# A change to a kernel

A Trainium2 kernel in raw Bass. Each change is traced through the code before it is run; then its result is given, and at the end why.

## The inputs

From the reference program:

~~~python
kernel_name = 'mk_adaln_d1_jaxref_r8_4a8789'
_drawn_inputs = setup_inputs
def setup_inputs(seed: int=0):
    np.random.seed(seed)
    _w = jnp.asarray
    def _L0_attn_setup():
        import jax, jax.numpy as jnp
        import numpy as np
        N_HEAD = 16
        key = jax.random.key(seed)
        k1, k2, k3 = jax.random.split(key, 3)
        B, T, C = (4, 256, 256)
        x = jax.random.normal(k1, (B, T, C), dtype=jnp.float32)
        w_attn = jax.random.normal(k2, (C, 3 * C), dtype=jnp.float32) * (1.0 / np.sqrt(C))
        b_attn = jnp.zeros((3 * C,), dtype=jnp.float32)
        w_proj = jax.random.normal(k3, (C, C), dtype=jnp.float32) * (1.0 / np.sqrt(C))
        b_proj = jnp.zeros((C,), dtype=jnp.float32)
        return {'x': x, 'w_attn': w_attn, 'b_attn': b_attn, 'w_proj': w_proj, 'b_proj': b_proj}
    _L0_attn_in = _L0_attn_setup()
    def _L0_ffn_setup():
        import jax, jax.numpy as jnp
        import numpy as np
        GROUP_SIZE = 64
        def ternary_quant(w_fp32, g=GROUP_SIZE):
            w = w_fp32.astype(jnp.bfloat16)
            w_g = w.reshape(-1, g)
            scale = jnp.clip(jnp.mean(jnp.abs(w_g), axis=-1, keepdims=True), 1e-08, None)
            q = jnp.clip(jnp.round(w_g / scale), -1, 1)
            w_hat = (q * scale).reshape(w.shape)
            return w + jax.lax.stop_gradient(w_hat - w)
        def rms_norm(x):
            eps = jnp.finfo(x.dtype).eps.astype(jnp.float32)
            xf = x.astype(jnp.float32)
            inv = jax.lax.rsqrt(jnp.mean(xf * xf, axis=-1, keepdims=True) + eps)
            return (xf * inv).astype(x.dtype)
        key = jax.random.key(seed)
        k1, k2, k3 = jax.random.split(key, 3)
        B, S, D = (2, 256, 256)
        H = 4 * D
        x = jax.random.normal(k1, (B, S, D), dtype=jnp.float32).astype(jnp.bfloat16)
        w_gate_up = jax.random.normal(k2, (2 * H, D), dtype=jnp.float32) * 0.02
        w_proj = jax.random.normal(k3, (D, H), dtype=jnp.float32) * 0.02
        return {'x': x, 'w_gate_up': w_gate_up, 'w_proj': w_proj}
    _L0_ffn_in = _L0_ffn_setup()
    _L0_c = _w((lambda *s: np.random.randn(*s).astype(np.float32) * 0.05)(4, 256))
    _L0_wmod = _w((lambda *s: np.random.randn(*s).astype(np.float32) * 0.05)(256, 6 * 256) * 256 ** (-0.5))
    _d = {'L0_attn_x': _L0_attn_in['x'], 'L0_attn_w_attn': _L0_attn_in['w_attn'], 'L0_attn_b_attn': _L0_attn_in['b_attn'], 'L0_attn_w_proj': _L0_attn_in['w_proj'], 'L0_attn_b_proj': _L0_attn_in['b_proj'], 'L0_ffn_w_gate_up': _L0_ffn_in['w_gate_up'], 'L0_ffn_w_proj': _L0_ffn_in['w_proj'], 'L0_c': _L0_c, 'L0_wmod': _L0_wmod}
    _x0 = _d['L0_attn_x']
    _d['L0_attn_x'] = jax.random.normal(jax.random.fold_in(jax.random.key(seed), 1), (4, 256, 256), dtype=_x0.dtype)
    del _x0
    return _d
def setup_inputs(seed=0):
    import zlib
    import numpy as np
    out = dict(_drawn_inputs(seed))
    spreads = {'L0_attn_b_attn': (0.0, 0.293), 'L0_attn_b_proj': (0.0, 0.303)}
    factors = {}
    for name, (base, spread) in spreads.items():
        noise = np.random.default_rng([zlib.crc32(name.encode()), seed]).standard_normal(out[name].shape)
        drawn = base * np.exp(spread * noise) if base else spread * noise
        out[name] = jnp.asarray(drawn.astype(out[name].dtype))
    for name, factor in factors.items():
        out[name] = (out[name] * factor).astype(out[name].dtype)
    return out
~~~

## The kernel

This version passes the check below. Parts that the changes do not touch are left out, as marked.

~~~python
from contextlib import ExitStack
import concourse.bass as bass
from concourse import mybir
F32 = mybir.dt.float32
F32R = mybir.dt.float32r
BF16 = mybir.dt.bfloat16
U16 = mybir.dt.uint16
ALU = mybir.AluOpType
ACT = mybir.ActivationFunctionType
AX = mybir.AxisListType
P = 128
BANK = 512
H = 16
LN_EPS = 1e-5
RMS_EPS = 2.0 ** -23
GROUP = 64
MASKED = -1e30
TERMS = [(0, 0), (0, 1), (0, 2), (1, 0), (1, 1), (2, 0)]
SHIFT_PARTS = 2
NU = H // 2
NRING = 3
NX = 2
QCH = 3
def plan(B, HT):
    ok = lambda b: 0 <= b < B
    steps = [("modT",), ("trA", 0), ("modc", 0), ("qk", 0), ("v", 0), ("trA", 1), ("qk", 1), ("grow",), ("modc", 1),
             ("v", 1)]
    steps += [("m", 0, u) for u in range(NU)] + [("maxT", 0), ("trA", 2), ("qk", 2)]
    for i in range(B):
        last = i == B - 1
        for u in range(NU):
            steps.append(("st", i, u))
            if ok(i + 1):
                steps.append(("m", i + 1, u))
            if u == 0 and i >= 1 and ok(i + 2):
                steps.append(("qk", i + 2))
            if u == 2 and ok(i - 2):
                steps += [("down", i - 2), ("ss", i - 2)]
            if u == 5 - last:
                steps.append(("pv", i, 0))
            if u == 1 + 3 * last and ok(i - 1):
                steps.append(("tr2", i - 1))
            if u in (3, 4) and i == 1:
                steps += [("wT", 2 * u - 2), ("wT", 2 * u - 1)]
        gu = [("gu", i - 1, u) for u in range(HT // 2)] if i >= 1 else [None] * 4
        steps += [gu[0], ("pv", i, 1)]
        if ok(i + 2):
            steps.append(("v", i + 2))
        steps.append(gu[1])
        if ok(i + 1):
            steps.append(("maxT", i + 1))
        if i == 0:
            steps += [("wT", n) for n in range(4)]
        steps.append(("wo", i))
        if ok(i + 3):
            steps.append(("trA", i + 3))
        steps += [gu[2], gu[3]]
        if i == 1:
            steps += [("wT", n) for n in range(8, 12)]
    steps += [("down", B - 2), ("ss", B - 2), ("tr2", B - 1)]
    steps += [("gu", B - 1, u) for u in range(HT // 2)] + [("down", B - 1), ("ss", B - 1)]
    return [s for s in steps if s]
def number(steps, kinds):
    return {s: n for n, s in enumerate(s for s in steps if s[0] in kinds)}
def adaln_block(nc, x, w_attn, b_attn, w_proj, b_proj, w_gate_up, w_down, c, wmod, out):
    B, T, C = x.shape
    D = C // H
    CT = C // P
    QB = T // P
    HID = w_down.shape[1]
    HT = HID // P
    GT = 2 * HT
    GU = HT // 2
    UW = 2 * 3 * P
    SCALE = float(D) ** -0.5
    KS = len(TERMS) * D
    KX = KS + SHIFT_PARTS
    NQ = GT * C + CT * HID
    QW = NQ // QCH
    QG = QW // GROUP
    STEPS = plan(B, HT)
    RING = number(STEPS, ("qk", "st", "m", "gu"))
    BANKS = number(STEPS, ("modT", "modc", "grow", "trA", "v", "pv", "wo", "down", "ss", "tr2", "maxT", "wT"))
    scratch = nc.dram_tensor("qk_parts", (2, 3, 2, C, T), BF16, kind="Internal").ap()
    gate_scratch = nc.dram_tensor("gates", (B, 2 * C), F32, kind="Internal").ap()
    ctx = ExitStack()
    with ctx:
        def sb(name, shape, dt=F32):
            return ctx.enter_context(nc.sbuf_tensor(name, shape, dt))
        def sem(name):
            return ctx.enter_context(nc.semaphore(name))
# ... lines 92 to 112 left out
        onescol = sb("onescol", [P, 1])
# ... lines 114 to 138 left out
        ms = sb("ms", [P, QB])
        rinv = sb("rinv", [P, QB])
        ob = sb("ob", [P, QB, C])
        with ExitStack() as start:
            def early(name, shape, dt=F32):
                return start.enter_context(nc.sbuf_tensor(name, shape, dt))
# ... lines 145 to 152 left out
        hsq = sb("hsq", [P, HT, T])
        hp = sb("hp", [P, 2, HT, T], F32R)
        h2p = sb("h2p", [P, 2, CT, T], F32R)
        qst.append(sb("qst1", [KX, H, T], BF16))
        U = [ctx.enter_context(nc.psum_tensor(f"U{i}", [P, 2, BANK], F32)) for i in range(NRING)]
        X = [ctx.enter_context(nc.psum_tensor(f"X{i}", [P, BANK], F32)) for i in range(NX)]
# ... lines 159 to 170 left out
        csil_ready, grow_ready = sem("csil_ready"), sem("grow_ready")
        wb_ready, wmask_ready, wsign_ready, wmag_ready, what_ready, wq_ready = (
            sem(n) for n in ("wb_ready", "wmask_ready", "wsign_ready", "wmag_ready", "what_ready", "wq_ready"))
        dve_step, pool_step = sem("dve_step"), sem("pool_step")
        var_ready, rstd_ready, xn_ready = sem("var_ready"), sem("rstd_ready"), sem("xn_ready")
        stack_in = [sem(f"stack_in{i}") for i in range(2)]
        qkhi_ready, wmin_ready, sum_ready = sem("qkhi_ready"), sem("wmin_ready"), sem("sum_ready")
        part_ready, parts_out, shift_ready, shift_in = (
            sem(n) for n in ("part_ready", "parts_out", "shift_ready", "shift_in"))
        xn2_var, rstd2_ready, xr_ready, x1_ready, xn2_ready, h2lo_ready = (
            sem(n) for n in ("xn2_var", "rstd2_ready", "xr_ready", "x1_ready", "xn2_ready", "h2lo_ready"))
        silu_ready, hhi_ready, hlo_ready, sq_ready, rinv_ready, out_ready, out_sent = (
            sem(n) for n in ("silu_ready", "hhi_ready", "hlo_ready", "sq_ready", "rinv_ready",
                             "out_ready", "out_sent"))
        def ring(*step):
            return U[RING[step] % NRING]
        def bank(*step):
            return X[BANKS[step] % NX]
        def frees(*step):
            if step in RING:
                return ring_free[RING[step] % NRING]
            return bank_free[BANKS[step] % NX]
        def filled(eng, *step):
            if step in RING:
                eng.wait_ge(ring_full, RING[step] + 1)
            else:
                eng.wait_ge(bank_full, BANKS[step] + 1)
        def read(eng, *step):
            if step in RING:
                eng.wait_ge(frees(*step), RING[step] // NRING + 1)
            else:
                eng.wait_ge(frees(*step), BANKS[step] // NX + 1)
        block = ctx.enter_context(nc.Block())
        @block.sync
        def _(sp):
            def load_x(b):
                sp.dma_start(xs[:, b, :, :], x[b].rearrange("(q p) c -> p q c", p=P)).then_inc(x_in[b], 16)
            def load_ternary(i):
                src = (w_gate_up[i * QW // C * P:(i + 1) * QW // C * P, :] if i < QCH - 1 else w_down)
                sp.dma_start(wraw[:, i * QW:(i + 1) * QW].rearrange("p (t n) -> p t n", n=C if i < QCH - 1 else HID),
                             src.rearrange("(t p) n -> p t n", p=P)).then_inc(wraw_in[i], 16)
# ... lines 212 to 246 left out
            def send_shift(b):
                read(sp, "maxT", b)
                for i in range(SHIFT_PARTS):
                    sp.dma_start(qst[b % 2][KS + i:KS + i + 1, :, :], mparts[:, i, :]).then_inc(shift_in, 16)
            def send_out(b):
                sp.wait_ge(out_ready, b + 1)
                sp.dma_start(out[b].rearrange("(q p) c -> p q c", p=P), ob[:, :, :]).then_inc(out_sent, 16)
# ... lines 254 to 281 left out
        def _(pool):
# ... lines 283 to 293 left out
            for a in range(2):
                nc.gpsimd.memset(onesz[:, a, D * a:D * a + D], 1.0).then_inc(const_ready, 1)
            nc.gpsimd.memset(onescol[:, :], 1.0).then_inc(const_ready, 1)
            nc.gpsimd.memset(expo[:, :], -0.5).then_inc(const_ready, 1)
            pool.wait_ge(const_ready, 8)
            def rsqrt(ready, count, out_, in_, done):
                pool.wait_ge(ready, count)
                nc.gpsimd.tensor_tensor(out_[:, :], in_[:, :], expo[:, :], ALU.pow).then_inc(done, 1)
            def residual(b):
                if b == 0:
                    pool.wait_ge(bpr_in, 16)
                    pool.wait_ge(gate_in, 16)
                if b >= 1:
                    pool.wait_ge(x1_ready, b)
                nc.gpsimd.tensor_tensor(gbp[:, :], gate[:, b, 0, :], bpr[:, :], ALU.mult).then_inc(pool_step, 1)
                pool.wait_ge(pool_step, b + 1)
                for q in range(QB):
                    nc.gpsimd.tensor_tensor(xr[:, q, :], xs[:, b, q, :], gbp[:, :], ALU.add).then_inc(xr_ready, 1)
            def scaled(i):
                mask = wmask[:, i * QW:(i + 1) * QW].rearrange("p (g n) -> p g n", n=GROUP)
                pool.wait_ge(wmask_ready, i + 1)
                nc.gpsimd.tensor_tensor(mask, mask, wscale[:, i * QG:(i + 1) * QG].unsqueeze(2).to_broadcast([P, QG, GROUP]),
                                        ALU.mult).then_inc(wmag_ready, 1)
            def hidden_low(b, u):
                n = GU * b + u
                pool.wait_ge(hhi_ready, n + 1)
                nc.gpsimd.tensor_tensor(hp[:, 1, 2 * u:2 * u + 2, :], hb[:, 2 * u:2 * u + 2, :],
                                        hp[:, 0, 2 * u:2 * u + 2, :].bitcast(F32), ALU.subtract).then_inc(hlo_ready, 1)
            def less_weights(i):
                cols = slice(i * QW, (i + 1) * QW)
                pool.wait_ge(what_ready, i + 1)
                nc.gpsimd.tensor_tensor(wmask[:, cols], wmask[:, cols], wb[:, cols], ALU.subtract)\
                    .then_inc(wmin_ready, 1)
            def square_sum(b, u):
                n = GU * b + u
                pool.wait_ge(sq_ready, n + 1)
                if u >= 2:
                    pool.wait_ge(sum_ready, GU * b + u - 1)
                if u >= 1:
                    nc.gpsimd.tensor_tensor(hsq[:, 0:2, :], hsq[:, 0:2, :], hsq[:, 2 * u:2 * u + 2, :],
                                            ALU.add).then_inc(sum_ready, 1)
                if u == GU - 1:
                    pool.wait_ge(sum_ready, GU * b + u)
                    nc.gpsimd.tensor_tensor(hsq[:, 0, :], hsq[:, 0, :], hsq[:, 1, :], ALU.add).then_inc(sum_ready, 1)
            def inverse_rms(b):
                read(pool, "ss", b)
                nc.gpsimd.tensor_tensor(rinv[:, :], ms[:, :], expo[:, :], ALU.pow).then_inc(rinv_ready, 1)
            def rsqrt1(b):
                rsqrt(var_ready, b + 1, rstd, vareps, rstd_ready)
            def rsqrt2(b):
                rsqrt(xn2_var, b + 1, rstd, vareps, rstd2_ready)
            rsqrt1(0)
            pool.wait_ge(rstd_ready, 1)
            nc.gpsimd.memset(kst[0][KS:KX, :, :], 1.0).then_inc(ones_ready, 1)
            pool.wait_ge(ones_ready, 1)
            rsqrt1(1)
            for i in range(2):
                nc.gpsimd.memset(vz[i][:, :, :, :], 0.0).then_inc(vz_zero, 1)
            pool.wait_ge(rstd_ready, 2)
            pool.wait_ge(vz_zero, 2)
            nc.gpsimd.memset(kst[1][KS:KX, :, :], 1.0).then_inc(ones_ready, 1)
            pool.wait_ge(ones_ready, 2)
            rsqrt1(2)
            scaled(0)
            for i in range(B):
                if i == 1:
                    scaled(2)
                    less_weights(1)
                if i >= 2:
                    inverse_rms(i - 2)
                if i + 3 < B:
                    rsqrt1(i + 3)
                residual(i)
                if i == 0:
                    less_weights(0)
                    scaled(1)
                if i == 1:
                    less_weights(2)
                if i >= 1:
                    for u in range(GU // 2):
                        hidden_low(i - 1, u)
                        square_sum(i - 1, u)
                rsqrt2(i)
                if i >= 1:
                    for u in range(GU // 2, GU):
                        hidden_low(i - 1, u)
                        square_sum(i - 1, u)
            inverse_rms(B - 2)
            for u in range(GU - 1):
                square_sum(B - 1, u)
            inverse_rms(B - 1)
        @block.scalar
        def _(act):
            act.dma_start(c_sb[:, :], c).then_inc(c_in, 16)
            act.dma_start(bqk_rows[:, :], b_attn[0:2 * C].rearrange("(s n) -> s n", s=2)).then_inc(bqk_in, 16)
# ... lines 389 to 392 left out
            def by_channel(dst, src, done):
                nc.scalar.activation(dst.rearrange("p (d h) -> p d h", h=H), src.rearrange("p (h d) -> p d h", d=D),
                                     ACT.Copy).then_inc(done, 1)
# ... lines 396 to 401 left out
            def modulated(step, b, scale, shift, outs):
                filled(act, step, b)
                for t in range(CT):
                    for o in outs:
                        last = nc.scalar.activation(o[:, t, :], bank(step, b)[:, t * T:(t + 1) * T], ACT.Identity,
                                                    scale=modc[:, scale + t, b:b + 1], bias=modc[:, shift + t, b:b + 1])
                last.then_inc(frees(step, b), 1)
            def modulated1(b):
                if b == 0:
                    read(act, "modc", 0)
                else:
                    filled(act, "v", b - 1)
                modulated("trA", b, 2, 0, (hT,))
            def modulated2(b):
                read(act, "modc", 1)
                if b >= 1:
                    filled(act, "gu", b - 1, GU - 1)
                modulated("tr2", b, 6, 4, (h2, h2p[:, 0, :, :]))
            def qk(b):
                filled(act, "qk", b)
                if b == 0:
                    read(act, "modT")
                if b >= 1:
                    act.wait_ge(part_ready, 6 * b)
                    act.wait_ge(parts_out, 16 * 3 * b)
                for t in range(2 * CT):
                    nc.scalar.activation(qkp[:, 0, t, :], ring("qk", b)[:, t // CT, (t % CT) * T:(t % CT + 1) * T],
                                         ACT.Identity, bias=bqk[:, t % CT, t // CT:t // CT + 1]).then_inc(qkhi_ready, 1)
            def probabilities(b, u):
                filled(act, "st", b, u)
                if b >= 1:
                    filled(act, "pv", b - 1, u // (NU // CT))
                nc.scalar.activation(probs[:, u, :], ring("st", b, u)[:, :, :].rearrange("p a n -> p (a n)")[:, 0:UW],
                                     ACT.Exp, scale=SCALE).then_inc(frees("st", b, u), 1)
            def silu(b, u):
                filled(act, "gu", b, u)
                n = GU * b + u
                if n >= 2:
                    read(act, "gu", *divmod(n - 2, GU))
                nc.scalar.activation(sg[:, u % 2, :], ring("gu", b, u)[:, 0, :], ACT.Silu).then_inc(silu_ready, 1)
            def hidden_high(b, u):
                read(act, "gu", b, u)
                if b >= 1:
                    filled(act, "ss", b - 1)
                hs = slice(2 * u, 2 * u + 2)
                nc.scalar.activation(hp[:, 0, hs, :], hb[:, hs, :], ACT.Copy).then_inc(hhi_ready, 1)
                nc.scalar.activation(hsq[:, hs, :], hb[:, hs, :], ACT.Square).then_inc(sq_ready, 1)
            def cast_weights(i):
                cols = slice(i * QW, (i + 1) * QW)
                act.wait_ge(wraw_in[i], 16)
                nc.scalar.activation(wb[:, cols], wraw[:, cols], ACT.Copy).then_inc(wb_ready, 1)
            def weight_signs(i):
                cols = slice(i * QW, (i + 1) * QW)
                act.wait_ge(wb_ready, i + 1)
                nc.scalar.activation(wsign[:, cols], wb[:, cols], ACT.Sign).then_inc(wsign_ready, 1)
            def weights(n):
                filled(act, "wT", n)
                src = bank("wT", n)[:, 0:BANK // 2].bitcast(BF16)
                if n < 8:
                    g, t = divmod(n, CT)
                    dst = wguT[:, t, g * BANK:(g + 1) * BANK]
                else:
                    dst = wdnT[:, 2 * (n - 8):2 * (n - 8) + 2, :]
                    src = src.rearrange("p (a n) -> p a n", n=C)
                nc.scalar.activation(dst, src, ACT.Copy).then_inc(frees("wT", n), 1)
            modulated1(0)
            qk(0)
# ... lines 469 to 477 left out
            for i in range(B):
                for u in range(NU):
                    probabilities(i, u)
                    if u == 0 and i >= 1 and i + 2 < B:
                        qk(i + 2)
                    if u == 1 + 3 * (i == B - 1) and i >= 1:
                        modulated2(i - 1)
                    if u in (3, 4) and i == 1:
                        weights(2 * u - 2)
                        weights(2 * u - 1)
                if i == 0:
                    for n in range(4):
                        weights(n)
                if i + 3 < B:
                    modulated1(i + 3)
                if i >= 1:
                    silu(i - 1, 0)
                    for u in range(1, GU):
                        silu(i - 1, u)
                        hidden_high(i - 1, u - 1)
                    hidden_high(i - 1, GU - 1)
                if i == 1:
                    for n in range(8, 12):
                        weights(n)
            modulated2(B - 1)
            silu(B - 1, 0)
            for u in range(1, GU):
                silu(B - 1, u)
                hidden_high(B - 1, u - 1)
            hidden_high(B - 1, GU - 1)
        @block.vector
        def _(dve):
            steps = [0]
            def link(*instructions):
                for ins in instructions:
                    ins.then_inc(dve_step, 1)
                steps[0] += len(instructions)
                dve.wait_ge(dve_step, steps[0])
            def moments(src, ready):
                link(*[nc.vector.bn_stats(bnst[:, q, :], src[:, q, :]) for q in range(QB)])
                link(*[nc.vector.bn_aggr(stat[:, q, :], bnst[:, q, :]) for q in range(QB)])
                nc.vector.tensor_scalar_add(vareps[:, :], stat[:, :, 1], LN_EPS).then_inc(ready, 1)
            def normalized(src, n, rsq, done):
                dve.wait_ge(rsq, n)
                for q in range(QB):
                    nc.vector.tensor_scalar(xn[:, q, :], src[:, q, :], stat[:, q, 0:1], rstd[:, q:q + 1],
                                            ALU.subtract, ALU.mult).then_inc(done, 1)
            def csil_columns():
                filled(dve, "modT")
                nc.vector.tensor_copy(bqk[:, :, :], bank("modT")[:, CT * B:CT * B + 2 * CT].rearrange("p (t s) -> p t s", s=2))
                nc.vector.tensor_copy(csT[:, :, :], bank("modT")[:, 0:CT * B].rearrange("p (t b) -> p t b", b=B))\
                    .then_inc(frees("modT"), 1)
            def modulation(n):
                filled(dve, "modc", n)
                part = bank("modc", n)[:, 0:4 * B].rearrange("p (j b) -> p j b", b=B)
                nc.vector.tensor_copy(modc[:, 4 * n:4 * n + 2, :], part[:, 0:2, :])
                nc.vector.tensor_scalar_add(modc[:, 4 * n + 2:4 * n + 4, :], part[:, 2:4, :], 1.0)\
                    .then_inc(frees("modc", n), 1)
            def gates():
                filled(dve, "grow")
                raw = bank("grow")[0:B, :]
                sgn, mag, res = grow[:, 0, :], grow[:, 1, :], grow[:, 2, :]
                link(nc.vector.tensor_scalar(sgn, raw, 0.0, 2.0, ALU.is_ge, ALU.mult))
                nc.vector.scalar_tensor_tensor(mag, sgn, -1.0, raw, ALU.add, ALU.mult).then_inc(frees("grow"), 1)
                read(dve, "grow")
                link(nc.vector.tensor_scalar_max(mag, mag, 0.25))
                nc.vector.scalar_tensor_tensor(res, sgn, -1.0, mag, ALU.add, ALU.mult).then_inc(grow_ready, 1)
            def magnitudes(i):
                cols = slice(i * QW, (i + 1) * QW)
                gs = slice(i * QG, (i + 1) * QG)
                mag = wmask[:, cols].rearrange("p (g n) -> p g n", n=GROUP)
                dve.wait_ge(wb_ready, i + 1)
                link(nc.vector.tensor_scalar(wmask[:, cols].bitcast(U16), wb[:, cols].bitcast(U16), 0x7FFF, None,
                                             ALU.bitwise_and))
                link(nc.vector.tensor_reduce(wabs[:, gs], mag, axis=AX.X, op=ALU.add))
                link(nc.vector.tensor_scalar_mul(wmean[:, gs], wabs[:, gs], 1.0 / GROUP))
                link(nc.vector.tensor_scalar_max(wscale[:, gs], wmean[:, gs], 1e-8))
                link(nc.vector.tensor_scalar_mul(wthr[:, gs], wscale[:, gs], 257.0 / 512.0))
            def threshold(i):
                mag = wmask[:, i * QW:(i + 1) * QW].rearrange("p (g n) -> p g n", n=GROUP)
                thr = wthr[:, i * QG:(i + 1) * QG]
                nc.vector.tensor_tensor(mag, mag, thr.unsqueeze(2).to_broadcast([P, QG, GROUP]),
                                        ALU.is_gt).then_inc(wmask_ready, 1)
            def signed(i):
                w = wmask[:, i * QW:(i + 1) * QW]
                dve.wait_ge(wsign_ready, i + 1)
                dve.wait_ge(wmag_ready, i + 1)
                nc.vector.tensor_tensor(w, w, wsign[:, i * QW:(i + 1) * QW], ALU.mult).then_inc(what_ready, 1)
            def plus_weights(i):
                w = wmask[:, i * QW:(i + 1) * QW]
                dve.wait_ge(wmin_ready, i + 1)
                nc.vector.tensor_tensor(w, w, wb[:, i * QW:(i + 1) * QW], ALU.add).then_inc(wq_ready, 1)
            def layernorm1(b):
                dve.wait_ge(x_in[b], 16)
                if b >= 1:
                    filled(dve, "trA", b - 1)
                if b >= 4:
                    filled(dve, "tr2", b - 4)
                moments(xs[:, b, :, :], var_ready)
                normalized(xs[:, b, :, :], b + 1, rstd_ready, xn_ready)
# ... lines 578 to 593 left out
            def part(b, n):
                if n == 0:
                    filled(dve, "qk", b)
                    for t in range(2 * CT):
                        dve.wait_ge(qkhi_ready, 2 * CT * b + CT * (t // CT + 1))
                        ins = nc.vector.scalar_tensor_tensor(
                            qk32[:, t, :], ring("qk", b)[:, t // CT, (t % CT) * T:(t % CT + 1) * T],
                            bqk[:, t % CT, t // CT:t // CT + 1], qkp[:, 0, t, :], ALU.add, ALU.subtract)
                        ins.then_inc(part_ready if t < 2 * CT - 1 else frees("qk", b), 1)
                elif n == 1:
                    read(dve, "qk", b)
                    dve.wait_ge(part_ready, 6 * b + 3)
                    nc.vector.tensor_copy(qkp[:, 1, :, :], qk32[:, :, :]).then_inc(part_ready, 2)
                else:
                    dve.wait_ge(part_ready, 6 * b + 5)
                    nc.vector.tensor_tensor(qkp[:, 2, :, :], qk32[:, :, :], qkp[:, 1, :, :], ALU.subtract)\
                        .then_inc(part_ready, 1)
            def maxima(b, u):
                filled(dve, "m", b, u)
                if b >= 1 and u == 0:
                    filled(dve, "maxT", b - 1)
                r = ring("m", b, u)
                nc.vector.tensor_reduce(nmax[:, 1, 2 * u:2 * u + 2], r[:, 0, :].rearrange("p (h n) -> p h n", n=T),
                                        axis=AX.X, op=ALU.max, negate=True)
                nc.vector.tensor_reduce(nmax[:, 0, 2 * u:2 * u + 2], r[:, 1, 0:2 * P].rearrange("p (h n) -> p h n", n=P),
                                        axis=AX.X, op=ALU.max, negate=True).then_inc(frees("m", b, u), 1)
            def shifts(b):
                filled(dve, "maxT", b)
                if b >= 1:
                    dve.wait_ge(shift_in, 16 * SHIFT_PARTS * b)
                m = bank("maxT", b)[0:H, 0:T]
                nc.vector.tensor_copy(mparts[:, 0, :], m).then_inc(shift_ready, 1)
                dve.wait_ge(shift_ready, b + 1)
                nc.vector.tensor_tensor(mparts[:, 1, :], m, mparts[:, 0, :], ALU.subtract).then_inc(frees("maxT", b), 1)
            def y(b, t):
                filled(dve, "pv", b, t)
                if b >= 1 and t == 0:
                    filled(dve, "wo", b - 1)
                link(nc.vector.reciprocal(rden[:, :], bank("pv", b, t)[:, T:2 * T]))
                nc.vector.tensor_tensor(yT[:, t, :], bank("pv", b, t)[:, 0:T], rden[:, :], ALU.mult)\
                    .then_inc(frees("pv", b, t), 1)
                read(dve, "pv", b, t)
            def add_attention(b):
                dve.wait_ge(gate_in, 16)
                filled(dve, "wo", b)
                last = [nc.vector.tensor_tensor(att[:, q, :], bank("wo", b)[:, q * C:(q + 1) * C], gate[:, b, 0, :],
                                                ALU.mult) for q in range(QB)][-1]
                last.then_inc(frees("wo", b), 1)
                read(dve, "wo", b)
                dve.wait_ge(xr_ready, QB * (b + 1))
                nc.vector.tensor_tensor(x1[b % 2][:, :, :], att[:, :, :], xr[:, :, :], ALU.add).then_inc(x1_ready, 1)
            def moments2(b):
                dve.wait_ge(x1_ready, b + 1)
                moments(x1[b % 2], xn2_var)
            def normalized2(b):
                filled(dve, "trA", min(b + 3, B - 1))
                normalized(x1[b % 2], b + 1, rstd2_ready, xn2_ready)
            def h2_low(b):
                read(dve, "tr2", b)
                nc.vector.tensor_tensor(h2p[:, 1, :, :], h2[:, :, :], h2p[:, 0, :, :].bitcast(F32), ALU.subtract)\
                    .then_inc(h2lo_ready, 1)
            def hidden_low(b, u):
                dve.wait_ge(hhi_ready, GU * b + u + 1)
                nc.vector.tensor_tensor(hp[:, 1, 2 * u:2 * u + 2, :], hb[:, 2 * u:2 * u + 2, :],
                                        hp[:, 0, 2 * u:2 * u + 2, :].bitcast(F32), ALU.subtract).then_inc(hlo_ready, 1)
            def hidden(b, u):
                dve.wait_ge(silu_ready, GU * b + u + 1)
                if b >= 1:
                    dve.wait_ge(sq_ready, GU * (b - 1) + u + 1)
                    dve.wait_ge(hlo_ready, GU * (b - 1) + u + 1)
                nc.vector.tensor_tensor(hb[:, 2 * u:2 * u + 2, :].rearrange("p a n -> p (a n)"), sg[:, u % 2, :],
                                        ring("gu", b, u)[:, 1, :], ALU.mult).then_inc(frees("gu", b, u), 1)
            def mean_square(b):
                filled(dve, "ss", b)
                nc.vector.tensor_scalar(ms[:, :], bank("ss", b)[:, 0:QB], 1.0 / HID, RMS_EPS, ALU.mult, ALU.add)\
                    .then_inc(frees("ss", b), 1)
            def output(b):
                filled(dve, "down", b)
                dve.wait_ge(rinv_ready, b + 1)
                last = [nc.vector.scalar_tensor_tensor(att[:, q, :], bank("down", b)[:, q * C:(q + 1) * C],
                                                       rinv[:, q:q + 1], gate[:, b, 1, :], ALU.mult, ALU.mult)
                        for q in range(QB)][-1]
                last.then_inc(frees("down", b), 1)
                read(dve, "down", b)
                if b >= 1:
                    dve.wait_ge(out_sent, 16 * b)
                nc.vector.tensor_tensor(ob[:, :, :], att[:, :, :], x1[b % 2][:, :, :], ALU.add).then_inc(out_ready, 1)
            layernorm1(0)
            csil_columns()
# ... lines 683 to 690 left out
            for n in range(3):
                part(1, n)
            values(1)
            for u in range(NU):
                maxima(0, u)
            shifts(0)
            part(2, 0)
            magnitudes(0)
            threshold(0)
            for i in range(B):
                a, m, f, d = i + 2 < B, i + 1 < B, i >= 1, i >= 2
                for u in range(NU):
                    if m:
                        maxima(i + 1, u)
                    if a and u == 1 and i >= 1:
                        part(i + 2, 0)
                    if a and u in (2, 3):
                        part(i + 2, u - 1)
                    if u == 4 and d:
                        mean_square(i - 2)
                    if u == 5:
                        if d:
                            output(i - 2)
                        if f and m:
                            h2_low(i - 1)
                    if u == 4 and i + 3 < B:
                        layernorm1(i + 3)
                    if i == 0 and u == 4:
                        signed(0)
                    if i == 0 and u == 6:
                        magnitudes(1)
                    if i == 1 and u == 0:
                        plus_weights(1)
                        signed(2)
                    if u == 6:
                        y(i, 0)
                if f and not m:
                    h2_low(i - 1)
                if i == 0:
                    plus_weights(0)
                    threshold(1)
                if i == 1:
                    plus_weights(2)
                if f:
                    hidden(i - 1, 0)
                y(i, 1)
# ... lines 737 to 742 left out
                if i == 0:
                    magnitudes(2)
                add_attention(i)
                moments2(i)
                if i == 0:
                    threshold(2)
                    signed(1)
                if f:
                    hidden(i - 1, 2)
                normalized2(i)
                if f:
                    hidden(i - 1, 3)
            mean_square(B - 2)
            output(B - 2)
            h2_low(B - 1)
            for u in range(GU):
                hidden(B - 1, u)
                if u >= 1:
                    hidden_low(B - 1, u - 1)
            hidden_low(B - 1, GU - 1)
            mean_square(B - 1)
            output(B - 1)
        @block.tensor
        def _(pe):
            mm = nc.tensor.matmul
            def mod_transposed():
                pe.wait_ge(const_ready, 8)
                pe.wait_ge(csil_ready, 1)
                pe.wait_ge(bqk_ordered, 1)
                for t in range(CT):
                    nc.tensor.transpose(bank("modT")[:, t * B:(t + 1) * B], c_sb[:, t * P:(t + 1) * P], ident[0:B, 0:B])
# ... lines 774 to 777 left out
            def mod_columns(n):
                read(pe, "modT")
                if n == 0:
                    pe.wait_ge(wmod_in, 16)
                else:
                    pe.wait_ge(gates_in, 16)
                for j in range(2):
                    for t in range(CT):
# ... lines 786 to 790 left out
            def gate_rows():
                pe.wait_ge(gates_in, 16)
                for n, j in enumerate((2, 5)):
                    for k in range(CT):
                        last = mm(bank("grow")[0:B, n * C:(n + 1) * C], csT[:, k, :], wmod_sb[:, k, j * C:(j + 1) * C],
                                  start=(k == 0), stop=(k == CT - 1))
                return last
            def transposed(step, b):
                pe.wait_ge(xn_ready if step == "trA" else xn2_ready, QB * (b + 1))
                for t in range(CT):
                    for q in range(QB):
                        last = nc.tensor.transpose(bank(step, b)[:, t * T + q * P:t * T + (q + 1) * P],
                                                   xn[:, q, t * P:(t + 1) * P], ident[:, :])
                return last
            def q_and_k(b):
                read(pe, "trA", b)
                if b == 0:
                    pe.wait_ge(wqk_ordered, 2 * CT)
                for s in range(2):
                    for t in range(CT):
# ... lines 811 to 835 left out
            def maxima(b):
                read(pe, "m", b, NU - 1)
                for q in range(QB):
                    last = nc.tensor.transpose(bank("maxT", b)[0:H, q * P:(q + 1) * P], nmax[:, q, :], ident[:, :])
                return last
# ... lines 841 to 855 left out
            def weighted_values(b, t):
# ... lines 857 to 871 left out
                return last
            def projection(b):
                for t in range(CT):
                    read(pe, "pv", b, t)
                if b == 0:
                    pe.wait_ge(wpr_in, 16)
                for q in range(QB):
                    for k in range(CT):
                        last = mm(bank("wo", b)[:, q * C:(q + 1) * C], yT[:, k, q * P:(q + 1) * P], wpr[:, k, :],
                                  start=(k == 0), stop=(k == CT - 1))
                return last
            def gate_up(b, u):
                pe.wait_ge(h2lo_ready, b + 1)
                if b == 0 and u == 0:
                    for n in (6, 7):
# ... lines 887 to 893 left out
                return last
            def down(b):
                if b == 0:
                    for n in (10, 11):
                        read(pe, "wT", n)
                for i in range(HT):
                    if i % 2 == 0:
                        pe.wait_ge(hlo_ready, GU * b + i // 2 + 1)
                    for q in range(QB):
                        for part in range(2):
                            last = mm(bank("down", b)[:, q * C:(q + 1) * C], hp[:, part, i, q * P:(q + 1) * P],
                                      wdnT[:, i, :], start=(i == 0 and q == 0 and part == 0),
                                      stop=(i == HT - 1 and q == QB - 1 and part == 1))
                return last
            def squares(b):
                tiles = (0,) if b < B - 1 else (0, 1, HT - 2, HT - 1)
                pe.wait_ge(sq_ready, GU * (b + 1))
                pe.wait_ge(sum_ready, GU * (b + 1) if b < B - 1 else GU * b + GU - 2)
                for q in range(QB):
                    for i in tiles:
                        last = mm(bank("ss", b)[:, q:q + 1], hsq[:, i, q * P:(q + 1) * P], onescol[:, :],
                                  start=(i == 0), stop=(i == tiles[-1]))
                return last
            def weights(n):
                for i in range(4):
                    if n < 8:
                        g, t = divmod(n, CT)
                        src = (4 * g + i) * C + t * P
                        pe.wait_ge(wq_ready, 1 if g < 2 else 2)
                    else:
                        src = GT * C + (i % 2) * HID + (2 * (n - 8) + i // 2) * P
                        pe.wait_ge(wq_ready, QCH)
                    last = nc.tensor.transpose(bank("wT", n)[:, 0:BANK // 2].bitcast(BF16)[:, i * P:(i + 1) * P],
                                               wmask[:, src:src + P], ident16[:, :])
                return last
            run = {"modT": mod_transposed, "modc": mod_columns, "grow": gate_rows,
                   "trA": lambda b: transposed("trA", b), "tr2": lambda b: transposed("tr2", b), "qk": q_and_k,
                   "v": v, "m": scores, "maxT": maxima, "st": shifted_scores, "pv": weighted_values,
                   "wo": projection, "gu": gate_up, "down": down, "ss": squares, "wT": weights}
            for step in STEPS:
                if step in RING:
                    if RING[step] >= NRING:
                        pe.wait_ge(ring_free[RING[step] % NRING], RING[step] // NRING)
                    run[step[0]](*step[1:]).then_inc(ring_full, 1)
                else:
                    if BANKS[step] >= NX:
                        pe.wait_ge(bank_free[BANKS[step] % NX], BANKS[step] // NX)
                    run[step[0]](*step[1:]).then_inc(bank_full, 1)
INS = ["L0_attn_x", "L0_attn_w_attn", "L0_attn_b_attn", "L0_attn_w_proj", "L0_attn_b_proj",
       "L0_ffn_w_gate_up", "L0_ffn_w_proj", "L0_c", "L0_wmod"]
def kernel(**inputs):
    import numpy as np
    import concourse.bacc as bacc
    from concourse import mybir as mb
    from concourse.bass_utils import run_bass_kernel_spmd
    nc = bacc.Bacc("TRN2", target_bir_lowering=False, num_devices=1)
    arrays, args = {}, []
    for name in INS:
        a = np.ascontiguousarray(inputs[name])
        arrays[f"in_{name}"] = a
        args.append(nc.dram_tensor(f"in_{name}", a.shape, mb.dt.from_np(a.dtype), kind="ExternalInput").ap())
    shape = arrays["in_L0_attn_x"].shape
    args.append(nc.dram_tensor("out_x", shape, mb.dt.float32, kind="ExternalOutput").ap())
    adaln_block(nc, *args)
    r = run_bass_kernel_spmd(nc, [arrays], core_ids=[0])
    return r.results[0]["out_x"]
~~~

## The check

Each version is built for the chip and then run in the instruction-level simulator with its race detector on. The run must end, and the outputs must be finite and agree with the reference within bounds. A version can fail by a data race, a semaphore race, a deadlock, NaN or inf, wrong values, a read of memory that it has not written, or a refusal by the build. The simulator fills memory that was never written with NaN and refuses most reads of bytes that still belong to an earlier tile.

## Change 1, to the kernel above

~~~diff
--- before.py
+++ after.py
@@ -36,12 +36,14 @@
                 steps.append(("qk", i + 2))
             if u == 2 and ok(i - 2):
                 steps += [("down", i - 2), ("ss", i - 2)]
+            if i == 1 and u in (4, 5):
+                steps += [('wT', 2 * u - 4), ('wT', 2 * u - 3)]
             if u == 5 - last:
                 steps.append(("pv", i, 0))
             if u == 1 + 3 * last and ok(i - 1):
                 steps.append(("tr2", i - 1))
-            if u in (3, 4) and i == 1:
-                steps += [("wT", 2 * u - 2), ("wT", 2 * u - 1)]
+            if i == 2 and u in (0, 1):
+                steps += [("wT", 2 * u + 8), ("wT", 2 * u + 9)]
         gu = [("gu", i - 1, u) for u in range(HT // 2)] if i >= 1 else [None] * 4
         steps += [gu[0], ("pv", i, 1)]
         if ok(i + 2):
@@ -55,10 +57,8 @@
         if ok(i + 3):
             steps.append(("trA", i + 3))
         steps += [gu[2], gu[3]]
-        if i == 1:
-            steps += [("wT", n) for n in range(8, 12)]
-    steps += [("down", B - 2), ("ss", B - 2), ("tr2", B - 1)]
-    steps += [("gu", B - 1, u) for u in range(HT // 2)] + [("down", B - 1), ("ss", B - 1)]
+    steps += [("tr2", B - 1), ("down", B - 2), ("ss", B - 2)]
+    steps += [("gu", B - 1, u) for u in range(HT // 2)] + [("down", B - 1), ("last_ss", B - 1)]
     return [s for s in steps if s]
 def number(steps, kinds):
     return {s: n for n, s in enumerate(s for s in steps if s[0] in kinds)}
@@ -79,7 +79,7 @@
     QW = NQ // QCH
     QG = QW // GROUP
     STEPS = plan(B, HT)
-    RING = number(STEPS, ("qk", "st", "m", "gu"))
+    RING = number(STEPS, ("qk", "st", "m", "gu", "last_ss"))
     BANKS = number(STEPS, ("modT", "modc", "grow", "trA", "v", "pv", "wo", "down", "ss", "tr2", "maxT", "wT"))
     scratch = nc.dram_tensor("qk_parts", (2, 3, 2, C, T), BF16, kind="Internal").ap()
     gate_scratch = nc.dram_tensor("gates", (B, 2 * C), F32, kind="Internal").ap()
@@ -336,7 +336,7 @@
                     pool.wait_ge(sum_ready, GU * b + u)
                     nc.gpsimd.tensor_tensor(hsq[:, 0, :], hsq[:, 0, :], hsq[:, 1, :], ALU.add).then_inc(sum_ready, 1)
             def inverse_rms(b):
-                read(pool, "ss", b)
+                read(pool, "ss" if b < B - 1 else "last_ss", b)
                 nc.gpsimd.tensor_tensor(rinv[:, :], ms[:, :], expo[:, :], ALU.pow).then_inc(rinv_ready, 1)
             def rsqrt1(b):
                 rsqrt(var_ready, b + 1, rstd, vareps, rstd_ready)
@@ -356,30 +356,32 @@
             rsqrt1(2)
             scaled(0)
             for i in range(B):
+                if i == 0:
+                    less_weights(0)
                 if i == 1:
+                    less_weights(1)
                     scaled(2)
-                    less_weights(1)
                 if i >= 2:
                     inverse_rms(i - 2)
                 if i + 3 < B:
                     rsqrt1(i + 3)
                 residual(i)
                 if i == 0:
-                    less_weights(0)
                     scaled(1)
                 if i == 1:
                     less_weights(2)
                 if i >= 1:
-                    for u in range(GU // 2):
-                        hidden_low(i - 1, u)
-                        square_sum(i - 1, u)
+                    hidden_low(i - 1, 0)
                 rsqrt2(i)
                 if i >= 1:
-                    for u in range(GU // 2, GU):
-                        hidden_low(i - 1, u)
+                    hidden_low(i - 1, 1)
+                    square_sum(i - 1, 1)
+                    for u in range(2, GU):
+                        if i < B - 1:
+                            hidden_low(i - 1, u)
                         square_sum(i - 1, u)
             inverse_rms(B - 2)
-            for u in range(GU - 1):
+            for u in range(1, GU - 1):
                 square_sum(B - 1, u)
             inverse_rms(B - 1)
         @block.scalar
@@ -482,9 +484,12 @@
                         qk(i + 2)
                     if u == 1 + 3 * (i == B - 1) and i >= 1:
                         modulated2(i - 1)
-                    if u in (3, 4) and i == 1:
-                        weights(2 * u - 2)
-                        weights(2 * u - 1)
+                    if i == 1 and u in (4, 5):
+                        weights(2 * u - 4)
+                        weights(2 * u - 3)
+                    if i == 2 and u in (0, 1):
+                        weights(2 * u + 8)
+                        weights(2 * u + 9)
                 if i == 0:
                     for n in range(4):
                         weights(n)
@@ -496,9 +501,6 @@
                         silu(i - 1, u)
                         hidden_high(i - 1, u - 1)
                     hidden_high(i - 1, GU - 1)
-                if i == 1:
-                    for n in range(8, 12):
-                        weights(n)
             modulated2(B - 1)
             silu(B - 1, 0)
             for u in range(1, GU):
@@ -664,9 +666,11 @@
                 nc.vector.tensor_tensor(hb[:, 2 * u:2 * u + 2, :].rearrange("p a n -> p (a n)"), sg[:, u % 2, :],
                                         ring("gu", b, u)[:, 1, :], ALU.mult).then_inc(frees("gu", b, u), 1)
             def mean_square(b):
-                filled(dve, "ss", b)
-                nc.vector.tensor_scalar(ms[:, :], bank("ss", b)[:, 0:QB], 1.0 / HID, RMS_EPS, ALU.mult, ALU.add)\
-                    .then_inc(frees("ss", b), 1)
+                step = ("ss" if b < B - 1 else "last_ss", b)
+                filled(dve, *step)
+                sums = bank(*step) if b < B - 1 else ring(*step)[:, 0, :]
+                nc.vector.tensor_scalar(ms[:, :], sums[:, 0:QB], 1.0 / HID, RMS_EPS, ALU.mult, ALU.add)\
+                    .then_inc(frees(*step), 1)
             def output(b):
                 filled(dve, "down", b)
                 dve.wait_ge(rinv_ready, b + 1)
@@ -694,40 +698,41 @@
             for u in range(NU):
                 maxima(0, u)
             shifts(0)
-            part(2, 0)
             magnitudes(0)
             threshold(0)
+            part(2, 0)
             for i in range(B):
                 a, m, f, d = i + 2 < B, i + 1 < B, i >= 1, i >= 2
                 for u in range(NU):
                     if m:
                         maxima(i + 1, u)
+                    if i < 2 and u == 0:
+                        signed(i)
                     if a and u == 1 and i >= 1:
                         part(i + 2, 0)
                     if a and u in (2, 3):
                         part(i + 2, u - 1)
-                    if u == 4 and d:
-                        mean_square(i - 2)
+                    if i < 2 and u == 3:
+                        plus_weights(i)
+                    if u == 4:
+                        if d:
+                            mean_square(i - 2)
+                        if i + 3 < B:
+                            layernorm1(i + 3)
+                        if i == 1:
+                            signed(2)
                     if u == 5:
+                        if i == 0:
+                            magnitudes(1)
                         if d:
                             output(i - 2)
                         if f and m:
                             h2_low(i - 1)
-                    if u == 4 and i + 3 < B:
-                        layernorm1(i + 3)
-                    if i == 0 and u == 4:
-                        signed(0)
-                    if i == 0 and u == 6:
-                        magnitudes(1)
-                    if i == 1 and u == 0:
-                        plus_weights(1)
-                        signed(2)
                     if u == 6:
                         y(i, 0)
                 if f and not m:
                     h2_low(i - 1)
                 if i == 0:
-                    plus_weights(0)
                     threshold(1)
                 if i == 1:
                     plus_weights(2)
@@ -746,15 +751,17 @@
                 moments2(i)
                 if i == 0:
                     threshold(2)
-                    signed(1)
                 if f:
                     hidden(i - 1, 2)
                 normalized2(i)
                 if f:
                     hidden(i - 1, 3)
+                if i == B - 1:
+                    hidden_low(i - 1, 2)
+                    hidden_low(i - 1, 3)
+            h2_low(B - 1)
             mean_square(B - 2)
             output(B - 2)
-            h2_low(B - 1)
             for u in range(GU):
                 hidden(B - 1, u)
                 if u >= 1:
@@ -897,6 +904,8 @@
                     for n in (10, 11):
                         read(pe, "wT", n)
                 for i in range(HT):
+                    if b == B - 1 and i == HT - 2:
+                        take(("last_ss", b))
                     if i % 2 == 0:
                         pe.wait_ge(hlo_ready, GU * b + i // 2 + 1)
                     for q in range(QB):
@@ -907,11 +916,12 @@
                 return last
             def squares(b):
                 tiles = (0,) if b < B - 1 else (0, 1, HT - 2, HT - 1)
+                sums = bank("ss", b) if b < B - 1 else ring("last_ss", b)[:, 0, :]
                 pe.wait_ge(sq_ready, GU * (b + 1))
                 pe.wait_ge(sum_ready, GU * (b + 1) if b < B - 1 else GU * b + GU - 2)
                 for q in range(QB):
                     for i in tiles:
-                        last = mm(bank("ss", b)[:, q:q + 1], hsq[:, i, q * P:(q + 1) * P], onescol[:, :],
+                        last = mm(sums[:, q:q + 1], hsq[:, i, q * P:(q + 1) * P], onescol[:, :],
                                   start=(i == 0), stop=(i == tiles[-1]))
                 return last
             def weights(n):
@@ -929,8 +939,8 @@
             run = {"modT": mod_transposed, "modc": mod_columns, "grow": gate_rows,
                    "trA": lambda b: transposed("trA", b), "tr2": lambda b: transposed("tr2", b), "qk": q_and_k,
                    "v": v, "m": scores, "maxT": maxima, "st": shifted_scores, "pv": weighted_values,
-                   "wo": projection, "gu": gate_up, "down": down, "ss": squares, "wT": weights}
-            for step in STEPS:
+                   "wo": projection, "gu": gate_up, "down": down, "ss": squares, "last_ss": squares, "wT": weights}
+            def take(step):
                 if step in RING:
                     if RING[step] >= NRING:
                         pe.wait_ge(ring_free[RING[step] % NRING], RING[step] // NRING)
@@ -939,6 +949,8 @@
                     if BANKS[step] >= NX:
                         pe.wait_ge(bank_free[BANKS[step] % NX], BANKS[step] // NX)
                     run[step[0]](*step[1:]).then_inc(bank_full, 1)
+            for step in STEPS[:-1]:
+                take(step)
 INS = ["L0_attn_x", "L0_attn_w_attn", "L0_attn_b_attn", "L0_attn_w_proj", "L0_attn_b_proj",
        "L0_ffn_w_gate_up", "L0_ffn_w_proj", "L0_c", "L0_wmod"]
 def kernel(**inputs):
~~~

### Trace

1. The hunks in order:
- plan: wT 4-7 move to i=1, u=4 and 5; wT 8-11 move to i=2, u=0 and 1; tr2(B-1) goes before down(B-2); the last `ss` becomes `last_ss`.
- RING gains `last_ss`, so the sums of the last batch use a U slot, ring_full and ring_free.
- `inverse_rms`: the step name for the last batch.
- Pool loop: less_weights, scaled, hidden_low and square_sum are reordered; square_sum(b,0) is gone; hidden_low(2,2) and (2,3) leave Pool. This touches wmask, hp, hsq, hlo_ready and sum_ready.
- ScalarE: weights(n) follow the plan.
- `mean_square`: reads bank or ring.
- VectorE: part(2,0), signed, plus_weights, magnitudes(1), layernorm1 and h2_low(B-1) move; hidden_low(2,2) and (2,3) are added at i=3.
- TensorE: `take`, called inside `down` before i=6; `squares` into `sums`; the loop is `STEPS[:-1]`.

2. Sizes: B=4, NU=8, HT=8, GU=4, QB=CT=2, QW=2048. BANKS runs: trA3 19, tr2(0) 20, wT4..7 21-24, pv(1,0) 25, pv(1,1) 26, v3 27, maxT2 28, wo1 29, wT8 30, wT9 31, tr2(1) 32, wT10 33, wT11 34, down0 35, ss0 36, ..., pv(3,1) 45, wo3 46, tr2(3) 47, down2 48, ss2 49, down3 50.

3. Does the ScalarE order match? At i=1 it runs probabilities(1,4), weights(4), weights(5), probabilities(1,5), weights(6), weights(7); TensorE issues st, m, wT, wT in those rounds. At i=2, u=1 ScalarE runs modulated2(1) and then weights(10), weights(11), and the plan has tr2(1) before wT10. The orders agree. wT9 reuses the bank of wo1, which add_attention(1) frees at the end of VectorE's round 1; that needs the earlier wo1 and `gate_in`. There is no cycle.

4. Can the weight chain deadlock? VectorE does threshold(0), part(2,0), maxima(1,0), signed(0). `dve.wait_ge(wmag_ready, i + 1)` needs scaled(0), which precedes the Pool loop. less_weights(0) then precedes rsqrt1(3), so plus_weights(0) at u=3 gets wmin_ready=1 before layernorm1(3) at u=4 raises var_ready to 4. Then threshold(1), residual(0), scaled(1), add_attention(0), moments2(0), threshold(2), rsqrt2(0), normalized2(0) follow.
In round 1, signed(1) at u=0 releases less_weights(1), and plus_weights(1) at u=3 gives wq_ready=2 before wT4 needs it. scaled(2) precedes signed(2) at u=4; less_weights(2) precedes plus_weights(2). Every counter rises in the order 0, 1, 2. Closed, with one limit: weight_signs and cast_weights are called in left-out ScalarE lines before its loop.

5. Does the later signed(2) read wsign after a tensor laid over `early` memory? The early list is left out. hp and hsq are first written by hidden_high(0,0), behind `read(act, "gu", 0, 0)`, whose increment is VectorE's hidden(0,0), after signed(2) in both versions. For h2p, the passing code already lets modulated2(0) run with no wait on signed(2), so an overlap there would have raced before. No new hazard is shown.

6. Does dropping square_sum(b,0) lose a wait? It only waited for sq_ready >= 4b+1. square_sum(b,1) waits for 4b+2, and both increments come from ScalarE, a strict FIFO. sum_ready still gains 4 per batch for b<3, and reaches 14 before the last squares, as `GU * b + GU - 2` asks. Closed.

7. `last_ss`: `take(("last_ss", b))` runs in down(3) at i=6; `STEPS[:-1]` drops the plan's own copy, so it is issued once. The U slot is separate from down3's X bank, so a `start` there cannot clear down's accumulation. It waits for sq_ready 16 and sum_ready 14, neither of which needs down(3). mean_square(3) uses ring_full and inverse_rms(3) uses ring_free of the same step. Names resolve, because `take` is defined before the step loop runs.

8. h2_low(3) before mean_square(2): it needs tr2(3) read, and tr2(3) is now issued before down(2). tr2(3) needs bank 45 freed by y(3,1) and xn2_ready=8. No cycle.

9. hlo_ready now has two incrementing engines inside one batch. For b=2 at i=3 Pool runs: hidden_low(2,0), rsqrt2(3), hidden_low(2,1), square_sum(2,1), (2,2), (2,3). VectorE runs: normalized2(3), hidden(2,3), hidden_low(2,2), hidden_low(2,3). Starting value after batches 0 and 1 is 8. Intended increments: Pool makes 9 and 10, VectorE makes 11 and 12.
The consumer is down(2): `pe.wait_ge(hlo_ready, GU * b + i // 2 + 1)`, with waits at 9, 10, 11, 12.

10. Question: is VectorE's increment for u=2 ordered after Pool's for u=1? VectorE's hidden_low(2,2) waits for `hhi_ready` >= 11, a ScalarE count. normalized2(3) waits for rstd2_ready 4, from rsqrt2(3), which stands before hidden_low(2,1) in Pool's program. So that wait covers at most hidden_low(2,0).
hidden(2,3) waits for silu_ready 12, sq_ready 8 and hlo_ready 8, the last two from batch 1. ScalarE's silu(2,u) and hidden_high(2,u) wait only on gu steps and ss(1). inverse_rms(1) precedes all of this on Pool. No printed line makes VectorE wait for hidden_low(2,1).

11. Consequence: after rsqrt2(3), Pool's hidden_low(2,1) and VectorE's hidden_low(2,2) may finish in either order. If VectorE is first, hlo_ready goes 9, 10 with hp[:, 1, 2:4] still pending, and the wait for 10 at i=2 in down(2) passes on the wrong increment. Even the wait for 11 can then be met by hidden_low(2,3). The wait for 10 can be met by different increments. The Trainium skill's overview says the engines run in parallel and synchronize only through semaphores, so nothing implicit orders these two.

12. Did the earlier arrangement have the same mix? There VectorE first incremented hlo_ready at hidden_low(3,0), after mean_square(2), which waits for ss(2); `squares` waits for sum_ready 12, made by square_sum(2,3), after hidden_low(2,3) on Pool. That chain ordered Pool's increments before VectorE's. In the new code the two VectorE increments come before mean_square(2), so the chain no longer covers them.

13. Weighing: the weight reorder, the bank order and `last_ss` trace clean. The mixed increments of hlo_ready at batch 2 are unordered whatever the timing, and an intermediate wait sits on them. The stale hp read in down(2) is the possible data race that follows from it. The forecast is a semaphore race on hlo_ready.

Verdict before the run: it fails with a semaphore race (chance of passing: 8 in 100).

### Result

The version failed with a semaphore race.

~~~text
SemaphoreRace: PE (I-2588) waits for semaphore $161 hlo_ready >= 10, which can be met by Pool (I-273) (incremented it to 10) and also by DVE (I-1106) (incremented it to 11): on hardware the wait may pass after either.
~~~

## Trying a fix

Steps 9 to 11 found it: hlo_ready >= 10 on PE, Pool's increment to 10 from hidden_low(2,1), DVE's to 11 from hidden_low(2,2). DVE must wait for Pool's tenth before its first; waiting there also covers hidden_low(2,3) and batch 3.

~~~diff
--- before.py
+++ after.py
@@ -758,4 +758,5 @@
                     hidden(i - 1, 3)
                 if i == B - 1:
+                    dve.wait_ge(hlo_ready, GU * (i - 1) + 2)
                     hidden_low(i - 1, 2)
                     hidden_low(i - 1, 3)
~~~

At i=3 the new wait asks for 10, which only Pool can have supplied; DVE's increments to 11 and 12 follow it in program order, so every PE count has one meaning. Pool needs rsqrt2(3) and hhi_ready 10 first. rsqrt2(3) follows moments2(3), already issued; hhi_ready 10 needs hidden(2,1), likely in the left-out lines before add_attention. No cycle is visible. The main risk is a second fault, hidden in the reordered weights or last_ss. Chance of passing: 86 in 100.

The patched version passed the check.

The run confirms that the added wait removes the semaphore race in the simulator; the patched version was not run on a chip. It cures the fault. It gives up the overlap of Pool's `hidden_low(2, 1)` with VectorE's `hidden_low(2, 2)`. "DVE must wait" is too strong: a second semaphore for VectorE's increments would serve too. The forecast's place for `hidden(2,1)` was a guess at left-out lines.

## Why change 1 failed

An intermediate wait on a shared count is sound when every increment that it did not count is ordered after the wait, or after the increments that it counted. This is the semaphore rule of the check.

In the passing kernel VectorE first incremented `hlo_ready` after `mean_square(2)`, behind `ss(2)` and `sum_ready` 12, which Pool reaches after `hidden_low(2, 3)`.

A chip could be harmed (not run): engines synchronize only through semaphores, by the overview page of the Trainium skill, and TensorE could read `hp[:, 1, 2:4]` before Pool writes it.

The trace in hindsight. The forecast before the first run was right. Steps 9 to 12 hold and decided it. Step 4 rested partly on left-out ScalarE lines and step 5 on the left-out early list. The patched version kept the weight reorder, the bank order and `last_ss` and passed, so the simulator shows no fault from them, although no run tested these hunks alone.

To carry over. When part of a loop's work moves to a second engine that increments the same counting semaphore, check that every increment which an intermediate wait does not count is ordered after that wait or after the increments it counts, and look for the wait that used to order the two engines.
